# DLRM forward pass: embedding lookups, pairwise feature dots, three-layer MLP

A Trainium2 kernel in raw Bass, and a series of changes to it. Each change is traced through the code, then its result is given.

The batch is 512, so `TILES` is 4, and the eight one-hot tables have 1000 rows, so `DEPTH` is 8. Eighteen tables are fetched by indirect DMA from the gpsimd queue and transposed on the tensor engine; the other eight are multiplied by one-hot tiles made on the vector and scalar engines, each table split into `tbl_hi` and `tbl_lo`. Features gather in `feat`, the `gram` matmuls form pairwise dots, the scalar and vector engines pick them into `pairs`, and `l1`, `l2`, `l3` run the MLP. The tensor and scalar engines both walk the step list `order`, and hand-placed semaphores order every buffer, ring slot and PSUM bank between engines and loads.

## The inputs

The reference program's inputs, by name, type and shape:

~~~text
r_dense_features: float32 [512, 128]
ids: int32 [512, 26]
tbl_0: float32 [125000, 128]
tbl_1: float32 [1000, 128]
tbl_2: float32 [12500, 128]
tbl_3: float32 [12500, 128]
tbl_4: float32 [1250, 128]
tbl_5: float32 [12500, 128]
tbl_6: float32 [1250, 128]
tbl_7: float32 [1000, 128]
tbl_8: float32 [1000, 128]
tbl_9: float32 [1000, 128]
tbl_10: float32 [1000, 128]
tbl_11: float32 [1000, 128]
tbl_12: float32 [12500, 128]
tbl_13: float32 [1000, 128]
tbl_14: float32 [1000, 128]
tbl_15: float32 [1000, 128]
tbl_16: float32 [1250, 128]
tbl_17: float32 [12500, 128]
tbl_18: float32 [1000, 128]
tbl_19: float32 [1250, 128]
tbl_20: float32 [1250, 128]
tbl_21: float32 [1250, 128]
tbl_22: float32 [12500, 128]
tbl_23: float32 [12500, 128]
tbl_24: float32 [12500, 128]
tbl_25: float32 [1000, 128]
W_top1: float32 [607, 512]
b_top1: float32 [512]
W_top2: float32 [512, 256]
b_top2: float32 [256]
W_top3: float32 [256, 1]
~~~

## The kernel

This version passes the check below.

~~~python
from contextlib import ExitStack
import concourse.bass as bass
from concourse import mybir
ALU = mybir.AluOpType
ACT = mybir.ActivationFunctionType
F32 = mybir.dt.float32
F32R = mybir.dt.float32r
I32 = mybir.dt.int32
P = 128
QUAD = 32
TABLES = 26
FEATURES = TABLES + 1
H1, H2 = 512, 256
M1, M2 = H1 // P, H2 // P
ONEHOT = [1, 7, 8, 9, 10, 11, 13, 14]
GATHERED = [f for f in range(TABLES) if f not in ONEHOT]
SLOTS = [0] + [f + 1 for f in GATHERED] + [f + 1 for f in ONEHOT] + [0]
DENSE_AGAIN = FEATURES
FIRST_ONEHOT = 1 + len(GATHERED)
PER_GROUP = 4
GROUPS = -(-len(GATHERED) // PER_GROUP)
RING = 8
TBL_P = 125
TBL_RING = 3
VEC_RING = 8
ACT_EVERY = 5
ACT_RING = 4
LENGTH = {"dense": 9, "onehot": 35, "group": 4, "gram": 17, "l1": 11, "l2": 9, "l3": 4}
GATHER, START, LANDING = 10.4, 72, 50
WARM_UP = 14
COUPLES = TABLES // 2
CHUNKS = -(-COUPLES // 4)
BLOCK = 4
GRAM_ROWS = (BLOCK - 1) * QUAD + FEATURES + 1
PART = 8
PARTS = P // (PART * BLOCK)
def pair_row(a, b):
    i, j = min(a, b), max(a, b)
    return P + i * FEATURES - i * (i + 1) // 2 + j - i - 1
def takes_second(slot, u):
    if slot == 0 or slot == DENSE_AGAIN:
        return slot == DENSE_AGAIN
    v, second = divmod(slot - 1, 2)
    return bool(second) if v > u else not second
def pe_order(tiles):
    order, clock = [], START
    groups = [("group", t, g) for t in range(tiles) for g in range(GROUPS)]
    landing = {(t, g): LANDING + GATHER * (t * len(GATHERED) + min((g + 1) * PER_GROUP, len(GATHERED)))
               for _, t, g in groups}
    def run(step):
        nonlocal clock
        order.append(step)
        clock += LENGTH[step[0]]
        while groups and landing[groups[0][1:]] <= clock:
            order.append(groups.pop(0))
            clock += LENGTH["group"]
    for h in range(len(ONEHOT)):
        run(("onehot", h, 0))
        if h == 0:
            run(("dense", 0, 0))
    layers = []
    for t in range(tiles):
        while layers and landing[t, GROUPS - 1] > clock:
            run(layers.pop(0))
        while groups and groups[0][1] <= t:
            clock = max(clock, landing[groups[0][1:]])
            run(groups.pop(0))
        for k in range(PARTS):
            run(("gram", t, k))
            while layers and (k == PARTS - 1 or layers[0][0] == "l3" or
                              layers[0][0] == "l1" and layers[0][2] < (1, 3, 4)[k]):
                run(layers.pop(0))
        last_l3 = [("l3", t - 1, 0)] if t else []
        layers = last_l3 + [("l1", t, m) for m in range(M1)] + [("l2", t, m) for m in range(M2)]
    layers[0:2] = layers[1::-1]
    for step in layers + [("l3", tiles - 1, 0)]:
        run(step)
    return order
def dlrm_tower_kernel(nc, dense, ids, ids_rows, tables, w_pairs, w_dense, w_top2, columns, second, out):
    B = dense.shape[0]
    TILES = B // P
    NH = len(ONEHOT)
    DEPTH = tables[ONEHOT[0]].shape[0] // TBL_P
    order = pe_order(TILES)
    units = [s for s in order if s[0] in ("dense", "group", "l3")]
    unit_of = {s: n for n, s in enumerate(units)}
    act_tiles = [n for n in range(NH * DEPTH) if n % ACT_EVERY == ACT_EVERY - 1]
    vec_tiles = [n for n in range(NH * DEPTH) if n % ACT_EVERY != ACT_EVERY - 1]
    def group_tables(g):
        return range(g * PER_GROUP, min((g + 1) * PER_GROUP, len(GATHERED)))
    ctx = ExitStack()
    with ctx:
        def sb(name, shape, dt=F32):
            return ctx.enter_context(nc.sbuf_tensor(name, shape, dt))
        def pb(name, shape, dt=F32):
            return ctx.enter_context(nc.psum_tensor(name, shape, dt))
        def sem(name):
            return ctx.enter_context(nc.semaphore(name))
        feat = sb("feat", [P, B, QUAD])
        dense_rows = sb("dense_rows", [P, TILES, P])
        dense_t = sb("dense_t", [P, B])
        rows = sb("rows", [P, RING, PER_GROUP, P])
        ids_sb = sb("ids_sb", [P, TILES, TABLES], I32)
        ident = sb("ident", [P, P])
        ids_all = sb("ids_all", [P, NH, B], I32)
        row_no_i = sb("row_no_i", [P, DEPTH], I32)
        row_no = sb("row_no", [P, DEPTH])
        minus_row_no = sb("minus_row_no", [P, DEPTH])
        tbl = sb("tbl", [P, TBL_RING, DEPTH, P])
        tbl_hi = sb("tbl_hi", [P, TBL_RING, DEPTH, P], F32R)
        tbl_lo = sb("tbl_lo", [P, TBL_RING, DEPTH, P], F32R)
        vec_onehot = sb("vec_onehot", [P, VEC_RING, B], F32R)
        act_onehot = sb("act_onehot", [P, ACT_RING, B], F32R)
        distance = sb("distance", [P, 2, B])
        w1 = sb("w1", [P, CHUNKS, H1])
        wd2 = sb("wd2", [P, 2, H1])
        wd = wd2[:, 0, :]
        y = wd2[0:1, 1, :]
        w2 = sb("w2", [P, M1, H2])
        columns_sb = sb("columns_sb", [P, M2 + M1 + M2])
        w3, b1, b2 = columns_sb[:, 0:M2], columns_sb[:, M2:M2 + M1], columns_sb[:, M2 + M1:]
        second_sb = sb("second_sb", [P, CHUNKS, PART], I32)
        pairs = sb("pairs", [P, 2, CHUNKS, P])
        h1 = sb("h1", [P, M1, P])
        h2 = sb("h2", [P, M2, P])
        unit_ps = [pb(f"unit_ps{i}", [P, B]) for i in range(2)]
        gram_ps = [pb(f"gram_ps{i}", [P, PART, P]) for i in range(2)]
        mlp_ps = [pb(f"mlp_ps{i}", [P, 4, P]) for i in range(2)]
        rows_landed = [sem(f"rows_landed{r}") for r in range(RING)]
        ids_landed = sem("ids_landed")
        ids_all_landed = [sem(f"ids_all_landed{h}") for h in range(NH)]
        dense_landed = sem("dense_landed")
        tbl_landed = [sem(f"tbl_landed{r}") for r in range(TBL_RING)]
        w1_landed = sem("w1_landed")
        wd_landed = sem("wd_landed")
        w2_landed = sem("w2_landed")
        columns_landed = sem("columns_landed")
        second_landed = sem("second_landed")
        ident_zeroed = sem("ident_zeroed")
        ident_ready = sem("ident_ready")
        iota_ready = sem("iota_ready")
        row_no_ready = sem("row_no_ready")
        pads_zeroed = sem("pads_zeroed")
        pairs_zeroed = sem("pairs_zeroed")
        wd_ready = sem("wd_ready")
        unit_ready = sem("unit_ready")
        unit_stored = sem("unit_stored")
        product_ready = sem("product_ready")
        product_stored = sem("product_stored")
        tbl_hi_ready = sem("tbl_hi_ready")
        tbl_lo_ready = sem("tbl_lo_ready")
        vec_onehot_ready = sem("vec_onehot_ready")
        vec_onehot_used = sem("vec_onehot_used")
        distance_ready = sem("distance_ready")
        act_onehot_ready = sem("act_onehot_ready")
        act_onehot_used = sem("act_onehot_used")
        gram_ready = sem("gram_ready")
        first_stored = sem("first_stored")
        second_stored = sem("second_stored")
        l1_ready = sem("l1_ready")
        h1_stored = sem("h1_stored")
        l2_ready = sem("l2_ready")
        h2_stored = sem("h2_stored")
        out_written = sem("out_written")
        block = ctx.enter_context(nc.Block())
        def halves(h):
            return [slice(0, DEPTH // 2), slice(DEPTH // 2, DEPTH)] if h == 0 else [slice(0, DEPTH)]
        def released(tiles, i, used):
            if tiles[i] % DEPTH == DEPTH - 1:
                return product_ready, tiles[i] // DEPTH + 1
            return used, sum(n % DEPTH != DEPTH - 1 for n in tiles[:i + 1])
        def product_bank(h):
            return gram_ps[h % 2][:, 0:B // P, :].rearrange("p a x -> p (a x)")
        def couple_parts(s, which, part, t):
            lo = s * QUAD + part * PART
            for q in range(4):
                n = len(range(q, COUPLES, 4))
                c0 = s * TABLES + 2 * q + which
                src = gram_ps[part % 2][QUAD * s:QUAD * s + FEATURES + 1, :, c0:c0 + 8 * (n - 1) + 1:8]
                dst = pairs[QUAD * q:QUAD * q + FEATURES + 1, t % 2, 0:n, lo:lo + PART]
                yield dst, src.rearrange("p x c -> p c x"), second_sb[QUAD * q:QUAD * q + FEATURES + 1, 0:n, :]
        @block.sync
        def _(sp):
            def load_table(h):
                if h >= TBL_RING:
                    sp.wait_ge(tbl_lo_ready, h - TBL_RING + 2)
                src = tables[ONEHOT[h]].rearrange("(p k) d -> p k d", k=DEPTH)
                even = TBL_P // 16 * 16
                sp.dma_start(tbl[0:even, h % TBL_RING, :, :], src[0:even]).then_inc(tbl_landed[h % TBL_RING], 16)
                sp.dma_start(tbl[even:TBL_P, h % TBL_RING, :, :], src[even:TBL_P]).then_inc(tbl_landed[h % TBL_RING], 16)
            def load_ids(h):
                sp.dma_start(ids_all[:, h, :], ids_rows[h:h + 1, :].broadcast_to((P, B)))\
                    .then_inc(ids_all_landed[h], 16)
            sp.dma_start(ids_sb[:, :, :], ids.rearrange("p (t f) -> p t f", t=TILES)).then_inc(ids_landed, 16)
            load_table(0)
            load_ids(0)
            load_table(1)
            load_ids(1)
            sp.dma_start(dense_rows[:, :, :], dense.rearrange("(t p) d -> p t d", p=P)).then_inc(dense_landed, 16)
            for h in range(2, NH):
                load_table(h)
                load_ids(h)
            sp.dma_start(second_sb[:, :, :], second.rearrange("p (c x) -> p c x", c=CHUNKS)).then_inc(second_landed, 16)
            sp.dma_start(wd2[:, :, :], w_dense.rearrange("(a p) n -> p a n", p=P)).then_inc(wd_landed, 16)
            sp.wait_ge(product_ready, NH - 2)
            for c in range(CHUNKS):
                sp.dma_start(w1[:, c, :], w_pairs[:, c * H1:(c + 1) * H1]).then_inc(w1_landed, 16)
            sp.dma_start(w2[:, :, :], w_top2.rearrange("(k p) n -> p k n", p=P)).then_inc(w2_landed, 16)
            sp.dma_start(columns_sb[:, :], columns).then_inc(columns_landed, 16)
            sp.wait_ge(unit_stored, len(units))
            sp.dma_start(out.rearrange("(a b) n -> a (b n)", a=1), y[:, :]).then_inc(out_written, 16)
            sp.wait_ge(out_written, 16)
        @block.gpsimd
        def _(pool):
            nc.gpsimd.memset(ident[:, :], 0.0).then_inc(ident_zeroed, 1)
            nc.gpsimd.iota(row_no_i[:, :], [[1, DEPTH]], base=0, channel_multiplier=DEPTH).then_inc(iota_ready, 1)
            pool.wait_ge(ident_zeroed, 1)
            nc.gpsimd.affine_select(out=ident[:, :], in_=ident[:, :], compare_op=ALU.not_equal, fill=1.0,
                                    base=0, pattern=[[-1, P]], channel_multiplier=1).then_inc(ident_ready, 1)
            pool.wait_ge(ids_landed, 16)
            for n in range(TILES * GROUPS):
                t, g = divmod(n, GROUPS)
                if n >= RING:
                    pool.wait_ge(unit_ready, unit_of[("group",) + divmod(n - RING, GROUPS)] + 1)
                for k, i in enumerate(group_tables(g)):
                    f = GATHERED[i]
                    nc.gpsimd.indirect_dma_start(
                        out=rows[:, n % RING, k, :], out_offset=None, in_=tables[f],
                        in_offset=bass.IndirectOffsetOnAxis(ap=ids_sb[:, t, f:f + 1], axis=0),
                    ).then_inc(rows_landed[n % RING], 16)
        @block.scalar
        def _(act):
            def table_hi(h):
                act.wait_ge(tbl_landed[h % TBL_RING], 32 * (h // TBL_RING + 1))
                if h >= TBL_RING:
                    act.wait_ge(product_ready, h - TBL_RING + 1)
                for ks in halves(h):
                    nc.scalar.activation(tbl_hi[0:TBL_P, h % TBL_RING, ks, :], tbl[0:TBL_P, h % TBL_RING, ks, :],
                                         ACT.Copy).then_inc(tbl_hi_ready, 1)
            def onehot_tiles(h):
                if h == 0:
                    act.wait_ge(row_no_ready, 2)
                act.wait_ge(ids_all_landed[h], 16)
                mine = [(i, n % DEPTH) for i, n in enumerate(act_tiles) if n // DEPTH == h]
                for i, k in mine:
                    if i >= 2:
                        act.wait_ge(act_onehot_ready, i - 1)
                    nc.scalar.activation(distance[0:TBL_P, i % 2, :], ids_all[0:TBL_P, h, :], ACT.Square,
                                         bias=minus_row_no[0:TBL_P, k:k + 1]).then_inc(distance_ready, 1)
                for i, k in mine:
                    if i >= ACT_RING:
                        act.wait_ge(*released(act_tiles, i - ACT_RING, act_onehot_used))
                    act.wait_ge(distance_ready, i + 1)
                    nc.scalar.activation(act_onehot[0:TBL_P, i % ACT_RING, :], distance[0:TBL_P, i % 2, :], ACT.Relu,
                                         bias=1.0, scale=-1.0).then_inc(act_onehot_ready, 1)
            table_hi(0)
            onehot_tiles(0)
            table_hi(1)
            for step in order:
                kind, a, b = step
                if kind == "onehot":
                    if a + 1 < NH:
                        onehot_tiles(a + 1)
                    if a + 2 < NH:
                        table_hi(a + 2)
                    act.wait_ge(product_ready, a + 1)
                    nc.scalar.activation(feat[:, :, FIRST_ONEHOT + a], product_bank(a), ACT.Copy)\
                        .then_inc(product_stored, 1)
                elif kind in ("dense", "group"):
                    ps = unit_ps[unit_of[step] % 2]
                    act.wait_ge(unit_ready, unit_of[step] + 1)
                    if kind == "dense":
                        nc.scalar.activation(dense_t[:, :].rearrange("p (t s x) -> p t s x", t=TILES, s=BLOCK),
                                             ps[:, :].rearrange("p (t x s) -> p t s x", t=TILES, s=BLOCK), ACT.Copy)
                        nc.scalar.activation(feat[:, :, 0], ps[:, :], ACT.Copy)
                        last = nc.scalar.activation(feat[:, :, DENSE_AGAIN], ps[:, :], ACT.Copy)
                    else:
                        n, s = len(group_tables(b)), 1 + group_tables(b)[0]
                        last = nc.scalar.activation(feat[:, a * P:(a + 1) * P, s:s + n],
                                                    ps[:, 0:n * P].rearrange("p (k x) -> p x k", x=P), ACT.Copy)
                    last.then_inc(unit_stored, 1)
                elif kind == "gram":
                    act.wait_ge(gram_ready, PARTS * a + b + 1)
                    if a == 0 and b == 0:
                        act.wait_ge(pairs_zeroed, 1)
                    if a >= 2 and b == 0:
                        act.wait_ge(l1_ready, M1 * (a - 1))
                    for s in range(4):
                        for dst, src, _ in couple_parts(s, 0, b, a):
                            last = nc.scalar.activation(dst, src, ACT.Copy)
                        last.then_inc(first_stored, 1)
                elif kind == "l1":
                    act.wait_ge(l1_ready, M1 * a + b + 1)
                    if a == 0 and b == 0:
                        act.wait_ge(columns_landed, 16)
                    if a and b == 0:
                        act.wait_ge(l2_ready, M2 * a)
                    nc.scalar.activation(h1[:, b, :], mlp_ps[b % 2][:, 0, :], ACT.Relu, bias=b1[:, b:b + 1])\
                        .then_inc(h1_stored, 1)
                elif kind == "l2":
                    act.wait_ge(l2_ready, M2 * a + b + 1)
                    if a and b == 0:
                        act.wait_ge(unit_ready, unit_of["l3", a - 1, 0] + 1)
                    nc.scalar.activation(h2[:, b, :], mlp_ps[b % 2][:, 1, :], ACT.Relu, bias=b2[:, b:b + 1])\
                        .then_inc(h2_stored, 1)
                elif kind == "l3":
                    act.wait_ge(unit_ready, unit_of[step] + 1)
                    if a == 0:
                        act.wait_ge(wd_ready, 1)
                    nc.scalar.activation(y[:, a * P:(a + 1) * P].rearrange("p (x s) -> p s x", s=BLOCK),
                                         unit_ps[unit_of[step] % 2][0:1, 0:P].rearrange("p (s x) -> p s x", s=BLOCK),
                                         ACT.Copy).then_inc(unit_stored, 1)
        @block.vector
        def _(dve):
            dve.wait_ge(iota_ready, 1)
            nc.vector.tensor_copy(row_no[:, :], row_no_i[:, :]).then_inc(row_no_ready, 1)
            nc.vector.tensor_scalar(minus_row_no[:, :], row_no_i[:, :], -1.0, None, ALU.mult).then_inc(row_no_ready, 1)
            nc.vector.memset(pairs[:, :, :, :], 0.0).then_inc(pairs_zeroed, 1)
            nc.vector.memset(feat[:, :, FEATURES + 1:QUAD], 0.0).then_inc(pads_zeroed, 1)
            dve.wait_ge(row_no_ready, 2)
            for h in range(NH):
                if h >= TBL_RING:
                    dve.wait_ge(product_ready, h - TBL_RING + 1)
                for c, ks in enumerate(halves(h)):
                    dve.wait_ge(tbl_hi_ready, h + 1 + min(h, 1) + c)
                    nc.vector.tensor_tensor(tbl_lo[0:TBL_P, h % TBL_RING, ks, :], tbl[0:TBL_P, h % TBL_RING, ks, :],
                                            tbl_hi[0:TBL_P, h % TBL_RING, ks, :].bitcast(F32), ALU.subtract)\
                        .then_inc(tbl_lo_ready, 1)
                    dve.wait_ge(ids_all_landed[h], 16)
                    for i, n in enumerate(vec_tiles):
                        k = n % DEPTH
                        if n // DEPTH != h or not ks.start <= k < ks.stop:
                            continue
                        if i >= VEC_RING:
                            dve.wait_ge(*released(vec_tiles, i - VEC_RING, vec_onehot_used))
                        nc.vector.tensor_scalar(vec_onehot[0:TBL_P, i % VEC_RING, :], ids_all[0:TBL_P, h, :],
                                                row_no[0:TBL_P, k:k + 1], None, ALU.is_equal)\
                            .then_inc(vec_onehot_ready, 1)
            dve.wait_ge(wd_landed, 16)
            nc.vector.tensor_tensor(wd[:, :], wd2[:, 0, :], wd2[:, 1, :], ALU.add).then_inc(wd_ready, 1)
            dve.wait_ge(second_landed, 16)
            for t in range(TILES):
                for part in range(PARTS):
                    for s in range(4):
                        dve.wait_ge(first_stored, 4 * (PARTS * t + part) + s + 1)
                        for dst, src, mask in couple_parts(s, 1, part, t):
                            last = nc.vector.copy_predicated(dst, mask, src)
                    last.then_inc(second_stored, 1)
        @block.tensor
        def _(pe):
            pe.wait_ge(ident_ready, 1)
            for _ in range(WARM_UP):
                nc.tensor.matmul(unit_ps[0][:, 0:P], ident[:, :], ident[:, :], start=True, stop=True)
            def bank(step):
                u = unit_of[step]
                if u >= 2:
                    pe.wait_ge(unit_stored, u - 1)
                return unit_ps[u % 2]
            def dense_unit():
                pe.wait_ge(dense_landed, 16)
                ps = bank(("dense", 0, 0))
                for t in range(TILES):
                    last = nc.tensor.transpose(ps[:, t * P:(t + 1) * P], dense_rows[:, t, :], ident[:, :])
                last.then_inc(unit_ready, 1)
            def group(t, g):
                n = t * GROUPS + g
                ps = bank(("group", t, g))
                pe.wait_ge(rows_landed[n % RING],
                           sum(16 * len(group_tables(m % GROUPS)) for m in range(n % RING, n + 1, RING)))
                for k in range(len(group_tables(g))):
                    last = nc.tensor.transpose(ps[:, k * P:(k + 1) * P], rows[:, n % RING, k, :], ident[:, :])
                last.then_inc(unit_ready, 1)
            def onehot_product(h):
                if h >= 2:
                    pe.wait_ge(product_stored, h - 1)
                for k in range(DEPTH):
                    if k in (ks.start for ks in halves(h)):
                        pe.wait_ge(tbl_lo_ready, h + 1 + min(h, 1) + k // (DEPTH // 2))
                    n = h * DEPTH + k
                    if n in act_tiles:
                        i = act_tiles.index(n)
                        pe.wait_ge(act_onehot_ready, i + 1)
                        tile, used = act_onehot[0:TBL_P, i % ACT_RING, :], act_onehot_used
                    else:
                        i = vec_tiles.index(n)
                        pe.wait_ge(vec_onehot_ready, i + 1)
                        tile, used = vec_onehot[0:TBL_P, i % VEC_RING, :], vec_onehot_used
                    nc.tensor.matmul(product_bank(h), tbl_hi[0:TBL_P, h % TBL_RING, k, :], tile,
                                     start=(k == 0), stop=False)
                    nc.tensor.matmul(product_bank(h), tbl_lo[0:TBL_P, h % TBL_RING, k, :], tile,
                                     start=False, stop=(k == DEPTH - 1))\
                        .then_inc(product_ready if k == DEPTH - 1 else used, 1)
            def gram(t, part):
                n = PARTS * t + part
                if part == 0:
                    if t == 0:
                        pe.wait_ge(pads_zeroed, 1)
                        pe.wait_ge(product_stored, NH)
                    pe.wait_ge(unit_stored, unit_of["group", t, GROUPS - 1] + 1)
                if n >= 2:
                    pe.wait_ge(second_stored, n - 1)
                for x in range(PART):
                    b = t * P + (part * PART + x) * BLOCK
                    last = nc.tensor.matmul(gram_ps[part % 2][0:GRAM_ROWS, x, 0:BLOCK * TABLES],
                                            feat[:, b:b + BLOCK, :].rearrange("p s f -> p (s f)")[:, 0:GRAM_ROWS],
                                            feat[:, b:b + BLOCK, 1:FEATURES], start=True, stop=True)
                last.then_inc(gram_ready, 1)
            def layer1(t, m):
                if t == 0 and m == 0:
                    pe.wait_ge(w1_landed, 16 * CHUNKS)
                    pe.wait_ge(wd_ready, 1)
                if t and m < 2:
                    pe.wait_ge(h2_stored, M2 * (t - 1) + m + 1)
                if m >= 2:
                    pe.wait_ge(h1_stored, M1 * t + m - 1)
                ps = mlp_ps[m % 2][:, 0, :]
                nc.tensor.matmul(ps, wd[:, m * P:(m + 1) * P], dense_t[:, t * P:(t + 1) * P], start=True, stop=False)
                if m == 0:
                    pe.wait_ge(second_stored, PARTS * (t + 1))
                for c in range(CHUNKS):
                    k = QUAD * min(4, COUPLES - 4 * c)
                    last = nc.tensor.matmul(ps, w1[0:k, c, m * P:(m + 1) * P], pairs[0:k, t % 2, c, :],
                                            start=False, stop=(c == CHUNKS - 1))
                last.then_inc(l1_ready, 1)
            def layer2(t, m):
                if t == 0 and m == 0:
                    pe.wait_ge(w2_landed, 16)
                for k in range(M1):
                    if m == 0:
                        pe.wait_ge(h1_stored, M1 * t + max(k + 1, M1 - 1))
                    last = nc.tensor.matmul(mlp_ps[m % 2][:, 1, :], w2[:, k, m * P:(m + 1) * P], h1[:, k, :],
                                            start=(k == 0), stop=(k == M1 - 1))
                last.then_inc(l2_ready, 1)
            def layer3(t):
                ps = bank(("l3", t, 0))
                for k in range(M2):
                    pe.wait_ge(h2_stored, M2 * t + k + 1)
                    last = nc.tensor.matmul(ps[0:1, 0:P], w3[:, k:k + 1], h2[:, k, :],
                                            start=(k == 0), stop=(k == M2 - 1))
                last.then_inc(unit_ready, 1)
            for kind, a, b in order:
                if kind == "dense":
                    dense_unit()
                elif kind == "group":
                    group(a, b)
                elif kind == "onehot":
                    onehot_product(a)
                elif kind == "gram":
                    gram(a, b)
                elif kind == "l1":
                    layer1(a, b)
                elif kind == "l2":
                    layer2(a, b)
                elif kind == "l3":
                    layer3(a)
def kernel(**inputs):
    import numpy as np
    from concourse import bacc
    from concourse.bass_utils import run_bass_kernel_spmd
    nc = bacc.Bacc("TRN2", target_bir_lowering=False, num_devices=1)
    arrays = {}
    def arg(name, a):
        a = np.ascontiguousarray(a)
        arrays[name] = a
        return nc.dram_tensor(name, a.shape, mybir.dt.from_np(a.dtype), kind="ExternalInput").ap()
    given = {k: np.asarray(v) for k, v in inputs.items()}
    B = given["ids"].shape[0]
    w_top1 = given["W_top1"]
    w_pairs = np.zeros((P, CHUNKS, H1), w_top1.dtype)
    second = np.zeros((P, CHUNKS, PART), np.int32)
    for u in range(COUPLES):
        c, q = divmod(u, 4)
        for slot in range(FEATURES + 1):
            other = 1 + 2 * u + int(takes_second(slot, u))
            second[QUAD * q + slot, c] = takes_second(slot, u)
            if slot != 2 + 2 * u:
                w_pairs[QUAD * q + slot, c] = w_top1[pair_row(SLOTS[slot], SLOTS[other])]
    dense = arg("dense", given["r_dense_features"])
    ids = arg("ids", given["ids"].reshape(B // P, P, TABLES).transpose(1, 0, 2).reshape(P, -1))
    ids_rows = arg("ids_rows", given["ids"].T[ONEHOT])
    tables = [arg(f"tbl_{f}_dram", given[f"tbl_{f}"]) for f in range(TABLES)]
    args = [
        arg("w_pairs", w_pairs.reshape(P, -1)),
        arg("w_dense", np.concatenate([w_top1[:P], w_top1[-P:]])),
        arg("w_top2", given["W_top2"]),
        arg("columns", np.concatenate([given[k].reshape(-1, P).T for k in ("W_top3", "b_top1", "b_top2")], axis=1)),
        arg("second", second.reshape(P, -1)),
    ]
    out = nc.dram_tensor("out", (B, 1), F32, kind="ExternalOutput").ap()
    dlrm_tower_kernel(nc, dense, ids, ids_rows, tables, *args, out)
    r = run_bass_kernel_spmd(nc, [arrays], core_ids=[0])
    return r.results[0]["out"]
~~~

## The check

Each version is built for the chip and then run in the instruction-level simulator with its race detector on. The run must end, and the outputs must be finite and agree with the reference within bounds. A version can fail by a data race (a PSUM bank conflict among them), a semaphore race, a deadlock, NaN or inf, wrong values, a read of memory that it has not written, or a refusal by the build. The simulator fills memory that was never written with NaN and refuses most reads of bytes that still belong to an earlier tile.

## Change 1, to the kernel above

~~~diff
--- before.py
+++ after.py
@@ -67,13 +67,10 @@
             run(groups.pop(0))
         for k in range(PARTS):
             run(("gram", t, k))
-            while layers and (k == PARTS - 1 or layers[0][0] == "l3" or
-                              layers[0][0] == "l1" and layers[0][2] < (1, 3, 4)[k]):
+            for _ in range(-(-len(layers) // (PARTS - k))):
                 run(layers.pop(0))
-        last_l3 = [("l3", t - 1, 0)] if t else []
-        layers = last_l3 + [("l1", t, m) for m in range(M1)] + [("l2", t, m) for m in range(M2)]
-    layers[0:2] = layers[1::-1]
-    for step in layers + [("l3", tiles - 1, 0)]:
+        layers = [("l1", t, m) for m in range(M1)] + [("l2", t, m) for m in range(M2)] + [("l3", t, 0)]
+    for step in layers:
         run(step)
     return order
 def dlrm_tower_kernel(nc, dense, ids, ids_rows, tables, w_pairs, w_dense, w_top2, columns, second, out):
@@ -202,9 +199,7 @@
                 load_ids(h)
             sp.dma_start(second_sb[:, :, :], second.rearrange("p (c x) -> p c x", c=CHUNKS)).then_inc(second_landed, 16)
             sp.dma_start(wd2[:, :, :], w_dense.rearrange("(a p) n -> p a n", p=P)).then_inc(wd_landed, 16)
-            sp.wait_ge(product_ready, NH - 2)
-            for c in range(CHUNKS):
-                sp.dma_start(w1[:, c, :], w_pairs[:, c * H1:(c + 1) * H1]).then_inc(w1_landed, 16)
+            sp.dma_start(w1[:, :, :], w_pairs.rearrange("p (c n) -> p c n", n=H1)).then_inc(w1_landed, 16)
             sp.dma_start(w2[:, :, :], w_top2.rearrange("(k p) n -> p k n", p=P)).then_inc(w2_landed, 16)
             sp.dma_start(columns_sb[:, :], columns).then_inc(columns_landed, 16)
             sp.wait_ge(unit_stored, len(units))
@@ -407,7 +402,7 @@
                 last.then_inc(gram_ready, 1)
             def layer1(t, m):
                 if t == 0 and m == 0:
-                    pe.wait_ge(w1_landed, 16 * CHUNKS)
+                    pe.wait_ge(w1_landed, 16)
                     pe.wait_ge(wd_ready, 1)
                 if t and m < 2:
                     pe.wait_ge(h2_stored, M2 * (t - 1) + m + 1)
~~~

The change spreads each tile's layer steps evenly over the next tile's gram steps, with `l3` closing its own tile's list, and loads `w1` in one DMA, issued without the `product_ready` wait and awaited at 16. Two things are to be checked: whether every wait in the new `order` is met by earlier steps on the other engines, and whether `w1_landed` at 16 means all of `w1` has landed.

The tensor and scalar engines both walk `order`. A tile's list holds seven layer steps, and where the landing loop has popped none, the four `gram` steps of the next tile take ceil(7/4) = 2, ceil(5/3) = 2, ceil(3/2) = 2 and 1 from its front. The landing loop also pops from the front, and the last `gram` step takes all that is left. So the layer steps of tile t - 1 follow that tile's own `gram` steps and precede every layer step of tile t.

`layer1` awaits `second_stored` at `PARTS * (t + 1)` and `h2_stored` of tile t - 1. The scalar engine awaits `l1_ready` at `M1 * (a - 1)` in `gram`, `l2_ready` at `M2 * a` in `l1`, and the `l3` unit of tile a - 1 in `l2`. `unit_of` is built from the same `order`. Each wait names the same or an earlier step, so none closes a circle.

One DMA writes all four chunks of `w1`, which no other instruction writes, and is the only source of `w1_landed`. The Trainium skill's "DMA: Bandwidth & Descriptors" says the full 16 means all data has landed. `layer1` awaits that 16 before its first read of `w1`.

Verdict: it passes the check.

Result: the version passed the check.

## Change 2, on top of change 1

~~~diff
--- before.py
+++ after.py
@@ -180,7 +180,7 @@
         def _(sp):
             def load_table(h):
                 if h >= TBL_RING:
-                    sp.wait_ge(tbl_lo_ready, h - TBL_RING + 2)
+                    sp.wait_ge(tbl_lo_ready, h - TBL_RING + 1)
                 src = tables[ONEHOT[h]].rearrange("(p k) d -> p k d", k=DEPTH)
                 even = TBL_P // 16 * 16
                 sp.dma_start(tbl[0:even, h % TBL_RING, :, :], src[0:even]).then_inc(tbl_landed[h % TBL_RING], 16)
~~~

The change lowers by one the `tbl_lo_ready` count that `load_table` awaits before it refills a slot of `tbl`. Two things are to be checked: whether the awaited count means that every read of the slot's previous table, by `table_hi` and by the subtraction into `tbl_lo`, has finished, and whether the `tbl_landed` wait in `table_hi` covers both DMAs of the table it converts.

`halves(0)` has two slices and every other table one, so `tbl_lo_ready` gains 2 for table 0 and 1 for each later table. `load_table(3)` refills slot 0 and now awaits 3 - 3 + 1 = 1. That count is posted by the subtraction of k = 0 to 3. The subtraction of k = 4 to 7 is a later vector instruction, behind four one-hot tiles and a wait for `tbl_hi_ready` at 2, and it reads `tbl` slot 0. The scalar engine's second conversion is not covered either, since the first subtraction awaits only `tbl_hi_ready` at 1. The DMAs of table 3 write all eight k of the slot, so their write to `tbl` races with that vector read.

`table_hi` awaits 32 per table, two DMAs of 16. For table 0 this holds, because table 3's load follows a subtraction that follows this wait. For slot 1, `load_table(4)` awaits 2, which table 0 alone supplies, so table 4's increments can mix into table 1's 32. The sync queue issues table 3's DMAs before table 4's, so the race on slot 0 is met first.

Verdict: it fails with a data race.

Result: the version failed with a data race.

~~~text
RaceCondition: Single-core race (core 0)
WRITE(tbl) without proper synchronization with prior op READ(tbl) which is DVE instruction #10, but this WRITE is only synchronized with DVE instructions through #5. The current op is SDMA packets on HWDGE queue of SP (qSPDynamicHW) engines 0,1,2,3,4,5,6,7,8,9,10,11,12,13,14,15 (#11 on engine 0).
Prior Instruction I-830 : DVE TensorTensor wait:S[tbl_hi_ready]>=2 out=[dt.float32r@tbl_lo_set+512:[[3072, 125], [1, 512]]] in=[dt.float32@tbl_set+512:[[3072, 125], [1, 512]], dt.float32@tbl_hi_set+512:[[3072, 125], [1, 512]]] op=AluOpType.subtract  update:S[tbl_lo_ready]++1
[cut]
~~~

## Change 3, on top of change 1

~~~diff
--- before.py
+++ after.py
@@ -368,9 +368,8 @@
             def onehot_product(h):
                 if h >= 2:
                     pe.wait_ge(product_stored, h - 1)
+                pe.wait_ge(tbl_lo_ready, h + 1)
                 for k in range(DEPTH):
-                    if k in (ks.start for ks in halves(h)):
-                        pe.wait_ge(tbl_lo_ready, h + 1 + min(h, 1) + k // (DEPTH // 2))
                     n = h * DEPTH + k
                     if n in act_tiles:
                         i = act_tiles.index(n)
~~~

The change replaces the `tbl_lo_ready` waits inside the `k` loop of `onehot_product`, placed at the start of each of the `halves`, with one wait for `h + 1` before the loop. Two things are to be checked: whether that count covers every slice of `tbl_lo` the product reads, and whether the `vec_onehot_ready` and `act_onehot_ready` waits order any slice it leaves out.

Table 0 is subtracted in two slices, k = 0 to 3 and k = 4 to 7, each adding 1 to `tbl_lo_ready`; every later table adds 1. For h = 0 the single wait is for 1, which covers only the first slice. For h of 1 and above, table h is finished at count h + 2, so `h + 1` reaches only through table h - 1.

The one-hot waits are then all that is left. On the vector queue, tiles 0 to 3 stand between the two subtractions of table 0, and tiles 5 to 7 stand behind the second. Tile n = 4 belongs to `act_tiles`, since 4 % 5 is 4. At k = 3 the tensor engine awaits `vec_onehot_ready` at 4, posted ahead of the second subtraction. At k = 4 it awaits `act_onehot_ready` at 1, posted by the scalar engine, which never awaits `tbl_lo_ready`. The matmul then reads `tbl_lo[0:TBL_P, 0, 4, :]` while the second subtraction may still be writing it: a data race on `tbl_lo`. Tile 24, the first of table 3, leaves the same hole, but product 0 runs before it.

Verdict: it fails with a data race.

Result: the version failed with a data race.

~~~text
RaceCondition: Single-core race (core 0)
READ(tbl_lo) without proper synchronization with prior op WRITE(tbl_lo) which is DVE instruction #10, but this READ is only synchronized with DVE instructions through #9.
Prior Instruction I-830 : DVE TensorTensor wait:S[tbl_hi_ready]>=2 out=[dt.float32r@tbl_lo_set+512:[[3072, 125], [1, 512]]] in=[dt.float32@tbl_set+512:[[3072, 125], [1, 512]], dt.float32@tbl_hi_set+512:[[3072, 125], [1, 512]]] op=AluOpType.subtract  update:S[tbl_lo_ready]++1
Current Instruction I-1305 :  PE Matmult out=[dt.float32@gram_ps0_set:[[1024, 128], [1, 512]]] in=[dt.float32r@act_onehot_set:[[2048, 125], [1, 512]], dt.float32r@tbl_lo_set+512:[[3072, 125], [1, 128]]] start_tensor_calc=False stop_tensor_calc=False tile_size=(128, 128) tile_position=(0, 0)  update:S[act_onehot_used]++1
~~~

## Change 4, to the kernel above

~~~diff
--- before.py
+++ after.py
@@ -202,9 +202,7 @@
                 load_ids(h)
             sp.dma_start(second_sb[:, :, :], second.rearrange("p (c x) -> p c x", c=CHUNKS)).then_inc(second_landed, 16)
             sp.dma_start(wd2[:, :, :], w_dense.rearrange("(a p) n -> p a n", p=P)).then_inc(wd_landed, 16)
-            sp.wait_ge(product_ready, NH - 2)
-            for c in range(CHUNKS):
-                sp.dma_start(w1[:, c, :], w_pairs[:, c * H1:(c + 1) * H1]).then_inc(w1_landed, 16)
+            sp.dma_start(w1[:, :, :], w_pairs.rearrange("p (c n) -> p c n", n=H1)).then_inc(w1_landed, 16)
             sp.dma_start(w2[:, :, :], w_top2.rearrange("(k p) n -> p k n", p=P)).then_inc(w2_landed, 16)
             sp.dma_start(columns_sb[:, :], columns).then_inc(columns_landed, 16)
             sp.wait_ge(unit_stored, len(units))
@@ -407,7 +405,7 @@
                 last.then_inc(gram_ready, 1)
             def layer1(t, m):
                 if t == 0 and m == 0:
-                    pe.wait_ge(w1_landed, 16 * CHUNKS)
+                    pe.wait_ge(w1_landed, 16)
                     pe.wait_ge(wd_ready, 1)
                 if t and m < 2:
                     pe.wait_ge(h2_stored, M2 * (t - 1) + m + 1)
~~~

The change loads `w1` in one DMA instead of one per chunk, drops the `product_ready` wait in front of it, and has `layer1` await 16 on `w1_landed`. Two things are to be checked: whether the `w1`, `w2` and `columns_sb` loads may be issued before the one-hot products finish, and whether `w1_landed` at 16 means that all chunks of `w1` have landed.

`w1`, `w2` and `columns_sb` are SBUF tensors of their own, each written only by its load. Their readers are `layer1`, `layer2`, `layer3` and the scalar engine's bias operands in `l1` and `l2`. `pe_order` runs all eight `onehot` steps before any `gram` step, and the first `l1` comes after tile 0's four `gram` steps. No instruction touches these buffers during the products, so the removed wait protected no access. Every table load still precedes them on the sync queue. `layer2` awaits `w2_landed`, the scalar engine awaits `columns_landed` before its first `l1`, and `layer3` reaches `w3` through `h2_stored`, which follows that wait.

The new DMA writes `w1[:, :, :]`, four chunks of 512 columns, from the same 2048 columns of `w_pairs`. It is the only instruction that increments `w1_landed`, and it adds 16. By the Trainium skill's "DMA: Bandwidth & Descriptors", the full 16 means that all of a DMA's data has landed. `layer1` awaits 16 at `t == 0 and m == 0`, before any matmul reads `w1`, so the wait can be met and covers every chunk.

Verdict: it passes the check.

Result: the version passed the check.

## Change 5, on top of change 1

~~~diff
--- before.py
+++ after.py
@@ -344,8 +344,6 @@
         @block.tensor
         def _(pe):
             pe.wait_ge(ident_ready, 1)
-            for _ in range(WARM_UP):
-                nc.tensor.matmul(unit_ps[0][:, 0:P], ident[:, :], ident[:, :], start=True, stop=True)
             def bank(step):
                 u = unit_of[step]
                 if u >= 2:
~~~

The change removes the `WARM_UP` matmuls of `ident` by itself into `unit_ps[0]` that the tensor engine ran before its first step. Two things are to be checked: whether every element of `unit_ps[0]` that the scalar engine reads is written by the unit that owns the bank at that time, and whether each later matmul and transpose gets the right PSUM accumulation state without them.

Three kinds of unit use the two `unit_ps` banks, and `unit_ps[0]` goes first to group (0, 0). The dense unit writes four transposes of 128 columns, and the scalar engine reads those 512. A group writes one transpose per table, 4 or 2 of them, and the scalar engine reads `ps[:, 0:n * P]` with the same n. `layer3` writes `ps[0:1, 0:P]`, and exactly that row is read. Each read awaits its own unit's `unit_ready`, so no element is left over from the removed matmuls.

In `onehot_product`, `layer2` and `layer3` the first matmul has `start=(k == 0)`; `layer1` opens with `start=True`, and `gram` sets it on every matmul. The Trainium skill's "PSUM — Partial Sum Buffer" says that such a first matmul clears the bank's written bits and overwrites. The transposes into `unit_ps[1]` never had a warm-up in front, and each reuse of either bank lands on an older unit's contents, so they depend on no seed. The removed matmuls raised no semaphore, `pe_order` does not use `WARM_UP`, and `pe.wait_ge(ident_ready, 1)` still orders the reads of `ident`.

Verdict: it passes the check.

Result: the version passed the check.

## Change 6, on top of change 1

~~~diff
--- before.py
+++ after.py
@@ -199,7 +199,9 @@
                 load_ids(h)
             sp.dma_start(second_sb[:, :, :], second.rearrange("p (c x) -> p c x", c=CHUNKS)).then_inc(second_landed, 16)
             sp.dma_start(wd2[:, :, :], w_dense.rearrange("(a p) n -> p a n", p=P)).then_inc(wd_landed, 16)
-            sp.dma_start(w1[:, :, :], w_pairs.rearrange("p (c n) -> p c n", n=H1)).then_inc(w1_landed, 16)
+            sp.wait_ge(product_ready, NH - 2)
+            for c in range(CHUNKS):
+                sp.dma_start(w1[:, c, :], w_pairs[:, c * H1:(c + 1) * H1]).then_inc(w1_landed, 16)
             sp.dma_start(w2[:, :, :], w_top2.rearrange("(k p) n -> p k n", p=P)).then_inc(w2_landed, 16)
             sp.dma_start(columns_sb[:, :], columns).then_inc(columns_landed, 16)
             sp.wait_ge(unit_stored, len(units))
@@ -402,7 +404,7 @@
                 last.then_inc(gram_ready, 1)
             def layer1(t, m):
                 if t == 0 and m == 0:
-                    pe.wait_ge(w1_landed, 16)
+                    pe.wait_ge(w1_landed, 16 * CHUNKS)
                     pe.wait_ge(wd_ready, 1)
                 if t and m < 2:
                     pe.wait_ge(h2_stored, M2 * (t - 1) + m + 1)
~~~

The change loads `w1` with one DMA per chunk after a wait for `product_ready` to reach `NH - 2`, and has `layer1` await `16 * CHUNKS` on `w1_landed`. Two things are to be checked: whether `w1_landed` reaches `16 * CHUNKS` exactly when all chunks have landed, and whether the one-hot products that `product_ready` counts need no load queued behind that wait.

The loop issues `CHUNKS` = 4 DMAs, one for each `w1[:, c, :]`, and each adds 16 to `w1_landed`; nothing else increments it. The total is 64, and `layer1` awaits `16 * CHUNKS` = 64. Any three DMAs supply at most 48, so 64 needs the full count of all four. The wait stands at `t == 0 and m == 0`, before the matmuls that read `w1` for c = 0 to 3, and later calls follow it on the tensor queue.

`product_ready` reaches `NH - 2` = 6 with the products of tables 0 to 5. Their tables and ids, along with `ids_sb` and `dense_rows`, are loaded ahead of the wait. The last `load_table` needs `tbl_lo_ready` at 6, which table 4's subtraction supplies. The vector engine awaits `wd_landed` only after its one-hot loop, and that load is ahead too. Behind the wait stand `w1`, `w2`, `columns_sb` and the output, which only layer steps or the final store use, and every `onehot` step precedes the first `l1` in `order`. The sync queue therefore moves on, and `w1` arrives.

Verdict: it passes the check.

Result: the version passed the check.
